# A change to a kernel

A Trainium2 kernel in raw Bass. Each change is traced through the code before it is run; then its result is given, and at the end why.

## The inputs

From the reference program:

~~~python
kernel_name = 'mk_gps_d1_gnn_r8_19b7ab'
~~~

The reference program's inputs, by name, type and shape:

~~~text
x: float32 [2500, 256]
src: int32 [42500]
dst: int32 [42500]
edge_attr_18: float32 [42500, 18]
edge_attr_256: float32 [42500, 256]
edge_attr_54: float32 [42500, 54]
L0_gnn_w_f1a: float32 [54, 64]
L0_gnn_w_f1b: float32 [64, 256]
L0_gnn_w_f2a: float32 [18, 64]
L0_gnn_w_f2b: float32 [64, 256]
L0_gnn_c1_wl: float32 [256, 256]
L0_gnn_c1_bl: float32 [256]
L0_gnn_c1_wr: float32 [256, 256]
L0_gnn_c2_wl: float32 [256, 256]
L0_gnn_c2_bl: float32 [256]
L0_gnn_c2_wr: float32 [256, 256]
L0_gnn_lin1_w: float32 [256, 256]
L0_gnn_lin1_b: float32 [256]
L0_gnn_lin2_w: float32 [256, 256]
L0_gnn_lin2_b: float32 [256]
L0_gnn_cat_w: float32 [512, 256]
L0_gnn_cat_b: float32 [256]
L0_gnn_gn_w: float32 [256]
L0_gnn_gn_b: float32 [256]
L0_gnn_gn_ms: float32 [256]
L0_mix_wq: float32 [256, 256]
L0_mix_bq: float32 [256]
L0_mix_wk: float32 [256, 256]
L0_mix_bk: float32 [256]
L0_mix_wv: float32 [256, 256]
L0_mix_bv: float32 [256]
L0_mix_wo: float32 [256, 256]
L0_mix_bo: float32 [256]
L0_ffn_W_gat: float32 [256, 16]
L0_ffn_att_src: float32 [4, 4]
L0_ffn_att_dst: float32 [4, 4]
L0_ffn_b_gat: float32 [16]
L0_ffn_ln_gamma: float32 [16]
L0_ffn_ln_beta: float32 [16]
L0_ffn_W1: float32 [4, 256, 512]
L0_ffn_b1: float32 [4, 512]
L0_ffn_W2: float32 [4, 512, 256]
L0_ffn_b2: float32 [4, 256]
L0_ffn_edge_index: int32 [2, 131072]
~~~

## The kernel

This version passes the check below. Parts that the changes do not touch are left out, as marked.

~~~python
from contextlib import ExitStack
import numpy as np
import concourse.bass as bass
from concourse import mybir
ALU = mybir.AluOpType
ACT = mybir.ActivationFunctionType
F32 = mybir.dt.float32
BF16 = mybir.dt.bfloat16
I32 = mybir.dt.int32
AX = mybir.AxisListType.X
RMAX = bass.bass_isa.ReduceOp.max
P = 128
N = 2500
C = 256
NB = 125
T = N // NB
NW = 500
NC = N // NW
BW = NW // NB
E1 = 42500
CT = 7
CH = P * CT
NCH = 48
# ... lines 24 to 29 stand in the diff
HEADS, NEXP = 4, 4
HE = HEADS * NEXP
TS = HE + HEADS
TD = 2 * HEADS
# ... lines 34 to 39 stand in the diff
CNT = 52
CCOLS = CNT * ROUNDS
# ... lines 42 to 46 left out
class Steps:
    def __init__(self, eng, sem):
        self.eng, self.sem, self.base, self.k = eng, sem, 0, 0
    def did(self, ins):
        ins.then_inc(self.sem, 1)
        self.k += 1
    def settle(self):
        self.eng.wait_ge(self.sem, self.base + self.k)
    def then(self, ins):
        self.did(ins)
        self.settle()
    def restart(self, base):
        self.base, self.k = base, 0
def build(nc, x, src, dst, ea54, ea256, edges, wf1aT, wf1b, wlrT, lin, catw, vecs,
          wkv, bkv, wq, wo, wgat, atts, attd, bgat, lng, lnb,
          w1, b1, w2, b2, out):
    with ExitStack() as ctx:
        def sb(name, shape, dt=F32):
            return ctx.enter_context(nc.sbuf_tensor(name, shape, dt))
        def sem(name):
            return ctx.enter_context(nc.semaphore(name))
        psum = ctx.enter_context(nc.psum_tensor("psum", [P, 8, 512], F32))
        bank = [psum[:, i, :] for i in range(8)]
        xn_d = nc.dram_tensor("xn_rows", [N, C], F32).ap()
# ... lines 71 to 76 stand in the diff
        ones = sb("ones", [P, P])
        iota = sb("iota", [P, P])
        hmask = sb("hmask", [P, P])
        stats = sb("stats", [P, T, 6])
        mv = sb("mv", [P, T, 2])
# ... lines 82 to 87 stand in the diff
        fbias = sb("fbias", [P, 4])
        srt = sb("srt", [P, 8])
        small = sb("small", [P, 2 * NWIN])
        ared = sb("ared", [P, 2 * NWIN])
        cellf = sb("cellf", [P, 8])
        celli = sb("celli", [P, 8], I32)
# ... lines 94 to 105 left out
        LOW = 20856
        low = sb("low", [P, LOW])
        HIGH = 15400
        high = sb("high", [P, HIGH])
        def cut(buf, off, *shape, dt=None):
            n = int(np.prod(shape))
            v = buf[:, off:off + n]
            if dt is not None:
                v = v.bitcast(dt)
                if dt == BF16:
                    shape = shape[:-1] + (shape[-1] * 2,)
            if len(shape) == 1:
                return v
            names = "abcd"[:len(shape)]
            return v.rearrange(f"p ({' '.join(names)}) -> p {' '.join(names)}",
                               **{c: s for c, s in zip(names[1:], shape[1:])})
# ... lines 122 to 124 left out
        mixT = cut(low, o, 2, N); o += 2 * N
# ... lines 126 to 129 left out
        wf = cut(low, o, C); o += C
        assert o <= LOW
        rows_n = cut(low, 0, T, C)
# ... lines 133 to 150 stand in the diff
        gate = [m[:, :, C:2 * C] for m in msgs]
# ... lines 152 to 159 left out
        HT = cut(high, o, 2, N)
        rows2 = cut(high, o, T, C); o += T * C
# ... lines 162 to 168 left out
        tab = cut(high, o, T, 24); o += T * 24
        td = cut(high, o, T, TD); o += T * TD
# ... lines 171 to 181 left out
        V = cut(high, o, G, TS); o += G * TS
# ... lines 183 to 185 left out
        wg = cut(high, o, 2, 24); o += 48
        attb = cut(high, o, 2 * HE); o += 2 * HE
        mx = cut(high, o, 16); o += 16
# ... lines 189 to 194 stand in the diff
        o = GATS
# ... lines 196 to 213 left out
        assert o <= 4096
# ... lines 215 to 221 stand in the diff
        s_vec = sem("vector_steps")
        s_vec2 = sem("vector_steps_second_half")
        s_mark = sem("waits_passed")
        s_act = sem("scalar_steps")
        s_fold = sem("folds_multiplied")
        s_foldc = sem("folds_copied")
        s_st = sem("stats_ready")
        s_sd = sem("deviation_ready")
        s_xn = sem("rows_normalised")
        s_xnd = sem("rows_stored")
        s_tp = sem("rows_transposed")
# ... lines 233 to 249 stand in the diff
        s_dl = sem("destinations_loaded")
        s_dm = sem("windows_measured")
        s_ar = sem("reduced_over_partitions")
# ... lines 253 to 272 left out
        s_ct = sem("cat_taken")
# ... lines 274 to 279 stand in the diff
        s_w1 = [sem(f"expert_weights_loaded{i}") for i in range(2)]
        s_gl = sem("gat_vectors_loaded")
        s_wg = sem("gat_weights_ready")
        s_tt = sem("tables_multiplied")
# ... lines 284 to 289 stand in the diff
        s_z = sem("logits_ready")
# ... lines 291 to 307 left out
        x_v = x.rearrange("(t p) c -> p t c", p=NB)
# ... lines 309 to 311 left out
        def over(v, *shape):
            return v.unsqueeze(len(shape) - 1).broadcast_to(shape)
# ... lines 314 to 320 stand in the diff
            sp.dma_start(high[0:64, 0:54], wf1aT).then_inc(s_w[0], 16)
            sp.dma_start(high[0:64, 64:64 + C], wf1b).then_inc(s_w[0], 16)
            sp.dma_start(cols[:, 0:2 * CMU], vecs).then_inc(s_w[0], 16)
            sp.dma_start(b1c[:, :], b1).then_inc(s_w[0], 16)
            sp.dma_start(wkv_s, wkv.rearrange("(k p) n -> p k n", p=P)).then_inc(s_w[1], 16)
            sp.dma_start(bkv_s, bkv.partition_broadcast(P)).then_inc(s_w[1], 16)
# ... lines 327 to 350 left out
            sp.dma_start(esrc, edges[0].rearrange("(p c) -> p c", p=P)).then_inc(s_el, 16)
            sp.dma_start(edst, edges[1].rearrange("(p c) -> p c", p=P)).then_inc(s_el, 16)
# ... lines 353 to 359 stand in the diff
            for i, v in enumerate((bgat, lng, lnb)):
                sp.dma_start(bgb[:, HE * i:HE * i + HE], v.partition_broadcast(P)).then_inc(s_gl, 16)
# ... lines 362 to 367 stand in the diff
            sp.dma_start(last[:, 0:TS], tsrc_d[N - 1, :].partition_broadcast(P)).then_inc(s_last, 16)
# ... lines 369 to 382 left out
        def _(pool):
# ... lines 384 to 394 left out
            with pool.Fori(0, npass) as p:
                with pool.Fori(0, NCH // DEPTH) as i:
                    for j in range(DEPTH):
                        pool.wait_ge(s_idx[j], (p * (NCH // DEPTH) + i) * 16 + 16)
                        pool.sem_inc(s_mark, 1)
                        for t in range(CT):
                            pool.indirect_dma_start(
                                gath[j][:, t, :], None, xn_d,
                                bass.IndirectOffsetOnAxis(ap=srci[:, j, t:t + 1], axis=0)).then_inc(s_gath[j], 16)
# ... lines 404 to 410 stand in the diff
                pool.wait_ge(s_ki, r + 1)
                pool.sem_inc(s_mark, 1)
                for t in range(G):
                    pool.indirect_dma_start(GA[:, t, :], None, tsrc_d,
                                            bass.IndirectOffsetOnAxis(ap=sI[:, t:t + 1], axis=0)).then_inc(s_gg, 16)
                    pool.indirect_dma_start(GB[:, t, :], None, tdst_d,
                                            bass.IndirectOffsetOnAxis(ap=dG[:, t:t + 1], axis=0)).then_inc(s_gg, 16)
# ... lines 418 to 422 left out
        def _(pe):
# ... lines 424 to 432 left out
            for b in range(2):
                for mm in range(2):
                    for k in range(2):
                        ins = pe.matmul(bank[5][:, 2 * b + mm:2 * b + mm + 1], linw[:, b, k, P * mm:P * mm + P],
# ... lines 437 to 495 stand in the diff
                pe.wait_ge(s_feat[j % 2], use * 16)
# ... lines 497 to 538 left out
            with pe.Fori(0, NC) as n:
# ... lines 540 to 551 left out
                for mm in range(2):
                    pe.wait_ge(s_ct, n * 2 + (mm + 1))
                    for k in range(4):
# ... lines 555 to 576 stand in the diff
            pe.matmul(bank[7][0:RB, 0:RB], zeros[:, 0:RB], zeros[:, 0:RB], start=True, stop=True,
# ... lines 578 to 618 left out
        def _(act):
# ... lines 620 to 622 left out
            act.sem_inc(s_wcp, 2)
            act.sem_inc(s_acc, 2)
            act.sem_inc(s_wt, 2)
            act.sem_inc(s_sc, 2)
            act.sem_inc(s_cs, 1)
            act.sem_inc(s_yt, 2)
            act.sem_inc(s_y, 2)
            act.sem_inc(s_h2, 4)
# ... lines 631 to 640 stand in the diff
            act.wait_ge(s_fold, 3)
# ... lines 642 to 671 stand in the diff
                with act.Fori(0, NWIN // 2) as i:
                    for w in range(2):
# ... lines 674 to 676 left out
                        act.copy(wsum[w], bank[w]).then_inc(s_wcp, 1)
            act.wait_ge(s_scat, npass * NCH + DEPTH)
            with act.Fori(0, NC) as n:
                act.wait_ge(s_cp, n * 2 + 2)
                for u in range(4):
                    act.wait_ge(s_de, n * 4 + (u + 1))
                    act.activation(L[:, u, :], bank[u][:, 0:NW], ACT.Identity,
                                   bias=fbias[:, u:u + 1]).then_inc(s_da, 1)
# ... lines 685 to 691 stand in the diff
                               accum_out=col(CVAR, mm)).then_inc(s_gs, 1)
# ... lines 693 to 700 stand in the diff
            for e in range(NEXP):
                with act.Fori(0, NC) as n:
                    r = n + e * NC
                    for h in range(2):
                        act.wait_ge(s_y, r * 2 + (h + 1))
                        for mm in range(HM):
                            act.wait_ge(s_h1, r * 8 + (h * 4 + mm + 1))
# ... lines 708 to 716 left out
            act.activation(es[0:NB], es[0:NB], ACT.Exp).then_inc(s_ez, 1)
            act.activation(el[0:NB], el[0:NB], ACT.Exp).then_inc(s_ez, 1)
            act.wait_ge(s_a1, 2)
            act.activation(sd[0:NB, :], sc[0:NB, :, 0], ACT.Sqrt, bias=epsc[0:NB, :]).then_inc(s_ez, 1)
            act.wait_ge(s_a1, 3)
            act.activation(gg[0:NB], gg[0:NB], ACT.Exp).then_inc(s_ez, 1)
        @block.vector
        def _(dve):
# ... lines 725 to 730 stand in the diff
            for g in range(4):
# ... lines 732 to 736 left out
            st.then(dve.tensor_copy(drel[:, :, :], drel[:, :, :].bitcast(I32)))
            st.did(dve.tensor_reduce(small[:, 0:NWIN], drel_w, AX, ALU.min))
# ... lines 739 to 760 stand in the diff
            st.did(TT(drel_w, drel_w, over(ared[:, 0:NWIN], P, NWIN, 2 * CT), ALU.add))
            st.then(TT(small[:, 0:NWIN], ared[:, NWIN:2 * NWIN], ared[:, 0:NWIN], ALU.add))
            st.then(dve.tensor_reduce(cellf[:, 0:1], small[:, 0:NWIN], AX, ALU.max))
# ... lines 764 to 766 left out
            st.did(TS1(basef[:, :], ared[0:1, 0:NWIN], -1.0, None, ALU.mult))
            st.settle()
            dve.tensor_copy(basei[:, :], basef[:, :]).then_inc(s_base, 1)
# ... lines 770 to 786 stand in the diff
            dve.wait_ge(s_kvs, T)
            st.settle()
            for c in range(2):
                st.did(TT(kvbd[:, c, 0, :], bank[6 + c][:, 0:P], hmask[:, :], ALU.mult))
                ins = TS1(kvbd[:, c, 1, :], hmask[:, :], bank[6 + c][:, P:P + 1], None, ALU.mult)
# ... lines 792 to 813 stand in the diff
            halves = (slice(0, 4), slice(4, CT))
            banks = (psum[:, 2:4, :].rearrange("p b (t c) -> p (b t) c", c=C),
                     psum[:, 4:6, :].rearrange("p b (t c) -> p (b t) c", c=C)[:, 0:CT - 4, :])
# ... lines 817 to 857 left out
            v0 = npass * 2 + v0
# ... lines 859 to 874 left out
            dve.wait_ge(s_ar, 2)
# ... lines 876 to 879 left out
            st.then(TS1(cellf[:, 1:3], cellf[:, 1:3], -MAGIC, 1.0, ALU.add, ALU.max))
            st.then(dve.tensor_copy(celli[:, 1:3], cellf[:, 1:3]))
            dve.sem_inc(s_mark, 1)
            srem = dve.value_load(celli[0:1, 1:2], min_val=1, max_val=EC // 8 - SORTS * NC)
            v0 = v0 + st.k
            def sort_step(s):
                st.did(dve.max(srt[:, :], ekey))
                st.settle()
                dve.sem_inc(s_mark, 1)
                st.did(dve.match_replace(ekey, srt[:, :], ekey, 0.0))
                st.then(dve.tensor_copy(kbuf[:, bass.ds(s * 8, 8)], srt[:, :]))
                dve.sem_inc(s_mark, 1)
            with dve.Fori(0, NC) as n:
                st.restart(n * (3 * SORTS) + v0)
                for u in range(4):
                    dve.wait_ge(s_da, n * 4 + (u + 5))
                    STT(L[:, u, :], L[:, u, :], 0.1, L[:, u, :], ALU.mult, ALU.max).then_inc(s_dL, 1)
# ... lines 897 to 911 stand in the diff
            dve.wait_ge(s_gq, 1)
# ... lines 913 to 930 stand in the diff
                    st.did(TT(V.rearrange("p a b -> p (a b)")[:, (2 * i + k) * HE:(2 * i + k + 1) * HE], wg[:, k, 0:HE],
                              attb[:, HE * i:HE * i + HE], ALU.mult))
            st.settle()
            for i in range(2):
                for k in range(2):
                    ins = dve.tensor_reduce(wg[:, k, HE + 4 * i:HE + 4 * i + 4],
                                            V.rearrange("p a b -> p (a b)")[:, (2 * i + k) * HE:(2 * i + k + 1) * HE]
                                            .rearrange("p (h e) -> p h e", h=HEADS), AX, ALU.add)
            ins.then_inc(s_wg, 1)
            dve.memset(zeros, 0.0).then_inc(s_zero, 1)
# ... lines 941 to 951 stand in the diff
            def indices(r):
                st.then(TS1(kI, kbuf[:, bass.ds(r * G, G)], -1.0, None, ALU.add))
# ... lines 954 to 958 left out
                dve.sem_inc(s_ki, 1) if False else None
# ... lines 960 to 991 left out
            v0 = st.k
# ... lines 993 to 1007 left out
            v0 = v0 + ROUNDS * per
# ... lines 1009 to 1013 left out
            v0 = rem * per + v0
# ... lines 1015 to 1116 left out
    out = nc.dram_tensor("out_rows", (N, C), F32, kind="ExternalOutput").ap()
# ... lines 1118 to 1120 left out
~~~

## The check

Each version is built for the chip and then run in the instruction-level simulator with its race detector on. The run must end, and the outputs must be finite and agree with the reference within bounds. A version can fail by a data race, a semaphore race, a deadlock, NaN or inf, wrong values, a read of memory that it has not written, or a refusal by the build. The simulator fills memory that was never written with NaN and refuses most reads of bytes that still belong to an earlier tile.

## Change 1, to the kernel above

~~~diff
--- before.py
+++ after.py
@@ -24,6 +24,7 @@
 WIN = 128
 NWIN = NCH // 2
 DEPTH = 3
+KV = 4
 BODY = 12
 E2 = 131072
 EC = E2 // P
@@ -34,6 +35,7 @@
 G = 6
 HG = 3
 ROUNDS = NC * NEXP
+SAFE = 16.0
 SORTS = 4
 KCAP = EC + 8
 RB = 50
@@ -71,6 +73,7 @@
         tsrc_d = nc.dram_tensor("source_rows", [N, TS], F32).ap()
         tdst_d = nc.dram_tensor("dest_rows", [N, TD], F32).ap()
         agg_d = nc.dram_tensor("counts", [RB, RB], F32).ap()
+        smax_d = nc.dram_tensor("segment_maxima", [N, HEADS], F32).ap()
         x_rows = sb("x_rows", [P, T, C])
         xT = sb("xT", [P, 2, N])
         ident = sb("ident", [P, P])
@@ -82,6 +85,8 @@
         sd = sb("sd", [P, T])
         rs = sb("rs", [P, T])
         epsc = sb("epsc", [P, 1])
+        tinyc = sb("tinyc", [P, 1])
+        gsum = sb("gsum", [P, 2, NC])
         NCOL = 14
         cols = sb("cols", [P, 2 * NCOL])
         b1c = sb("b1c", [P, NEXP * HM])
@@ -133,18 +138,24 @@
         m = T * C
         wkv_s = cut(low, m, 2, 512); m += 1024
         bkv_s = cut(low, m, 512); m += 512
-        kraw = cut(low, m, 2, C); m += 512
-        kexp = cut(low, m, 2, C); m += 512
-        vrow = cut(low, m, 2, 2, P + 1); m += 4 * (P + 1)
+        kraw = cut(low, m, KV, C); m += KV * C
+        kexp = cut(low, m, KV, C); m += KV * C
+        vrow = cut(low, m, KV, 2, P + 1); m += KV * 2 * (P + 1)
         kvbd = cut(low, m, 2, 2, P); m += 512
         assert m <= 4 * HTW
         m = 0
         qraw = cut(low, m, 2, NW); m += 2 * NW
+        qrel = cut(low, m, 2, NW); m += 2 * NW
         qexp = cut(low, m, 2, NW); m += 2 * NW
         nrm = cut(low, m, 2, NW); m += 2 * NW
         att = cut(low, m, 2, NW); m += 2 * NW
         assert m <= T * C
         Y = cut(low, 0, T, NEXP, C)
+        smt = cut(low, 0, N, HEADS)
+        smf = cut(low, 0, N * HEADS)
+        smr = cut(low, N * HEADS, N * HEADS)
+        smo = cut(low, N * HEADS, N)
+        niota = cut(low, N * HEADS + N, N)
         o = 0
         msgs = [cut(high, o + i * CT * 2 * C, CT, 2 * C) for i in range(DEPTH)]; o += DEPTH * CT * 2 * C
         gath = [m[:, :, 0:C] for m in msgs]
@@ -189,6 +200,14 @@
         mall = cut(high, o, 16); o += 16
         GATS = o
         o = 4096
+        ssrc = cut(high, o, EC, dt=I32); o += EC
+        sdst = cut(high, o, EC, dt=I32); o += EC
+        sidx = cut(high, o, 1, dt=I32); o += 1
+        sdf = cut(high, o, 1); o += 1
+        srow = cut(high, o, TS); o += TS
+        srel = cut(high, o, HEADS); o += HEADS
+        smx = cut(high, o, T, HEADS); o += T * HEADS
+        o = 4096
         hid = [cut(high, o + i * HM * HALF, HM, HALF) for i in range(2)]; o += 2 * HM * HALF
         outer = [cut(high, o + i * HG * T * TS, HG, T, TS) for i in range(2)]; o += 2 * HG * T * TS
         assert o <= 4096 + T * C, o
@@ -215,7 +234,7 @@
         def col(i, mm):
             return cols[:, 2 * i + mm:2 * i + mm + 1]
         (CBL1, CBL2, CLB1, CLB2, CCAT, CGW, CGB, CGM, CBQ, CBO, CMU, CA, CBB, CVAR) = range(NCOL)
-        s_x = sem("x_loaded")
+        s_x = [sem(f"x_loaded{g}") for g in range(NC)]
         s_w = [sem(f"weights_loaded{i}") for i in range(3)]
         s_cst = sem("constants_made")
         s_pool = sem("pool_steps")
@@ -233,17 +252,16 @@
         s_tc = sem("transposes_copied")
         s_kv = sem("kv_multiplied")
         s_kvu = sem("kv_taken")
-        s_km = sem("k_clipped")
+        s_km = sem("k_biased")
         s_ke = sem("k_exponent")
         s_pk = sem("k_feature_ready")
         s_kvs = sem("kv_summed")
         s_bd = sem("kv_masked")
         s_q = sem("q_multiplied")
-        s_qr = sem("q_taken")
-        s_qm = sem("q_clipped")
         s_qe = sem("q_exponent")
         s_pq = sem("q_feature_ready")
         s_qn = sem("attention_multiplied")
+        s_nr = sem("normaliser_taken")
         s_at = sem("attention_normalised")
         s_wo = sem("mix_multiplied")
         s_mix = sem("mix_taken")
@@ -274,6 +292,8 @@
         s_gs = sem("graphnorm_squares")
         s_gv = sem("graphnorm_steps")
         s_gq = sem("graphnorm_root")
+        s_gn = sem("graphnorm_applied")
+        s_gc = sem("graphnorm_coefficients")
         s_yT = sem("sum_by_feature_ready")
         s_yb = sem("sum_transposed")
         s_x1 = sem("sum_rows_ready")
@@ -284,6 +304,15 @@
         s_tm = sem("logits_reduced")
         s_tb = sem("tables_ready")
         s_ts = sem("tables_stored")
+        s_wide = sem("span_compared")
+        s_se = sem("slow_edges_loaded")
+        s_sv = sem("slow_vector_steps")
+        s_si = sem("slow_sources_ready")
+        s_sg = sem("slow_sources_gathered")
+        s_sm = sem("slow_maxima_by_partition")
+        s_sr = sem("slow_maxima_reduced")
+        s_sd2 = sem("slow_maxima_stored")
+        s_sl = sem("slow_maxima_loaded")
         s_last = sem("last_source_loaded")
         s_ki = sem("round_indices_ready")
         s_gg = sem("round_gathered")
@@ -314,7 +343,7 @@
         @block.sync
         def _(sp):
             for g in range(NC):
-                sp.dma_start(x_rows[0:NB, BW * g:BW * g + BW, :], x_v[:, BW * g:BW * g + BW, :]).then_inc(s_x, 16)
+                sp.dma_start(x_rows[0:NB, BW * g:BW * g + BW, :], x_v[:, BW * g:BW * g + BW, :]).then_inc(s_x[g], 16)
             sp.dma_start(drel[:, :, :].bitcast(I32), dst.rearrange("c p t -> p c t")).then_inc(s_dl, 16)
             sp.dma_start(wlr, wlrT.rearrange("w (k p) n -> p w k n", p=P)).then_inc(s_w[0], 16)
             sp.dma_start(linw, lin.rearrange("b (k p) n -> p b k n", p=P)).then_inc(s_w[0], 16)
@@ -353,7 +382,7 @@
             for e in range(2):
                 sp.dma_start(W1s[e], w1[e].rearrange("(k p) n -> p k n", p=P)).then_inc(s_w1[e], 16)
                 sp.dma_start(W2s[e], w2[e].rearrange("(k p) n -> p k n", p=P)).then_inc(s_w1[e], 16)
-            sp.wait_ge(s_yT, 1)
+            sp.wait_ge(s_yT, NC)
             sp.dma_start(wg[:, :, 0:HE], wgat.rearrange("(k p) n -> p k n", p=P)).then_inc(s_gl, 16)
             sp.dma_start(attb[:, 0:HE], atts.partition_broadcast(P)).then_inc(s_gl, 16)
             sp.dma_start(attb[:, HE:2 * HE], attd.partition_broadcast(P)).then_inc(s_gl, 16)
@@ -362,6 +391,15 @@
             sp.dma_start(b2b, b2.rearrange("e c -> (e c)").partition_broadcast(P)).then_inc(s_gl, 16)
             sp.wait_ge(s_tb, 1)
             sp.dma_start(tsrc_d.rearrange("(t p) c -> p t c", p=NB), tab[0:NB, :, 0:TS]).then_inc(s_ts, 16)
+            sp.wait_ge(s_wide, 1)
+            wide = sp.value_load(celli[0:1, 3:4], min_val=0, max_val=1)
+            with sp.If(wide):
+                sp.dma_start(ssrc, edges[0].rearrange("(p c) -> p c", p=P)).then_inc(s_se, 16)
+                sp.dma_start(sdst, edges[1].rearrange("(p c) -> p c", p=P)).then_inc(s_se, 16)
+                sp.wait_ge(s_sr, 1)
+                sp.dma_start(smax_d.rearrange("n h -> (n h)").unsqueeze(0), smr[0:1, :]).then_inc(s_sd2, 16)
+                sp.wait_ge(s_sd2, 16)
+                sp.dma_start(smx[0:NB], smax_d.rearrange("(t p) h -> p t h", p=NB)).then_inc(s_sl, 16)
             sp.wait_ge(s_tb, 2)
             sp.dma_start(tdst_d.rearrange("(t p) c -> p t c", p=NB), td[0:NB]).then_inc(s_ts, 16)
             sp.wait_ge(s_ts, 32)
@@ -404,7 +442,18 @@
             pool.wait_ge(s_dm, 2)
             pool.partition_all_reduce(ared[:, 0:1], small[:, 0:1], P, RMAX).then_inc(s_ar, 1)
             pool.wait_ge(s_tm, 1)
-            pool.partition_all_reduce(mall[0:NB, 0:4], mx[0:NB, 0:4], NB, RMAX).then_inc(s_ar, 1)
+            pool.partition_all_reduce(mall[:, 0:8], mx[:, 0:8], P, RMAX).then_inc(s_ar, 1)
+            pool.wait_ge(s_wide, 1)
+            wide = pool.value_load(celli[0:1, 3:4], min_val=0, max_val=1)
+            with pool.If(wide):
+                pool.wait_ge(s_ts, 16)
+                with pool.Fori(0, EC) as c:
+                    pool.wait_ge(s_si, c + 1)
+                    pool.sem_inc(s_mark, 1)
+                    pool.indirect_dma_start(srow, None, tsrc_d,
+                                            bass.IndirectOffsetOnAxis(ap=sidx, axis=0)).then_inc(s_sg, 16)
+                pool.wait_ge(s_sm, 1)
+                pool.partition_all_reduce(smr, smf, P, RMAX).then_inc(s_sr, 1)
             pool.wait_ge(s_ts, 32)
             rem = pool.value_load(celli[0:1, 2:3], min_val=1, max_val=(EC - G * ROUNDS) // G + 1)
             def gathers(r):
@@ -437,59 +486,69 @@
                                         col(CBL1 + b, k), start=(k == 0), stop=(k == 1))
             ins.then_inc(s_fold, 1)
             pe.wait_ge(s_cst, 1)
-            def turn_rows(rows, ready0, used0):
-                for g in range(NC):
-                    pe.wait_ge(s_xn, ready0 + BW * (g + 1))
-                    for k in range(2):
-                        u = used0 + 2 * g + k
-                        if u >= 4:
-                            pe.wait_ge(s_tc, u - 3)
-                        for b in range(BW):
-                            ins = pe.transpose(bank[u % 4][:, NB * b:NB * b + NB],
-                                               rows[0:NB, BW * g + b, P * k:P * k + P], ident[0:NB, 0:NB])
-                        ins.then_inc(s_tp, 1)
+            def turn_rows(rows, g, ready, used, banks):
+                pe.wait_ge(s_xn, ready + BW * (g + 1))
+                for k in range(2):
+                    u = used + 2 * g + k
+                    if 2 * g + k >= len(banks):
+                        pe.wait_ge(s_tc, u - len(banks) + 1)
+                    for b in range(BW):
+                        ins = pe.transpose(banks[(2 * g + k) % len(banks)][:, NB * b:NB * b + NB],
+                                           rows[0:NB, BW * g + b, P * k:P * k + P], ident[0:NB, 0:NB])
+                    ins.then_inc(s_tp, 1)
             pe.wait_ge(s_foldc, 2)
-            turn_rows(rows_n, 0, 0)
+            for g in range(NC):
+                turn_rows(rows_n, g, 0, 0, bank[0:4])
             pe.wait_ge(s_w[1], 16 * 5)
             def kv_sum(t):
                 pe.wait_ge(s_pk, t + 1)
                 for c in range(2):
-                    ins = pe.matmul(bank[6 + c][:, 0:P + 1], kraw[0:NB, t % 2, P * c:P * c + P],
-                                    vrow[0:NB, t % 2, c, :], start=(t == 0), stop=(t == T - 1))
+                    ins = pe.matmul(bank[6 + c][:, 0:P + 1], kexp[0:NB, t % KV, P * c:P * c + P],
+                                    vrow[0:NB, t % KV, c, :], start=(t == 0), stop=(t == T - 1))
                 ins.then_inc(s_kvs, 1)
+            pe.wait_ge(s_foldc, 3)
             for t in range(T):
-                pe.wait_ge(s_tc, 2 * (t // BW) + 2)
-                if t >= 2:
-                    pe.wait_ge(s_kvu, t - 1)
-                else:
-                    pe.wait_ge(s_foldc, 3)
+                pe.wait_ge(s_tc, 2 * NC if t >= 2 else 2)
+                if t >= KV:
+                    pe.wait_ge(s_kvu, t - KV + 1)
                 for k in range(2):
-                    ins = pe.matmul(bank[4 + t % 2][0:NB, :], xT[:, k, NB * t:NB * t + NB], wkv_s[:, k, :],
+                    ins = pe.matmul(bank[(4, 5, 2, 3)[t % KV]][0:NB, :], xT[:, k, NB * t:NB * t + NB], wkv_s[:, k, :],
                                     start=(k == 0), stop=(k == 1))
                 ins.then_inc(s_kv, 1)
-                if t >= 1:
-                    kv_sum(t - 1)
+                if t >= 2:
+                    kv_sum(t - 2)
+            kv_sum(T - 2)
             kv_sum(T - 1)
-            pe.wait_ge(s_tc, 2 * NC)
-            with pe.Fori(0, NC) as n:
+            def queries(n):
                 for c in range(2):
                     for k in range(2):
                         ins = pe.matmul(bank[c][:, 0:NW], wq_s[:, k, P * c:P * c + P], xT[:, k, bass.ds(n * NW, NW)],
                                         start=(k == 0), stop=(k == 1))
                     ins.then_inc(s_q, 1)
-                pe.wait_ge(s_bd, 1)
+            def attend(n):
                 for c in range(2):
-                    pe.wait_ge(s_pq, n * 2 + c + 1)
+                    pe.wait_ge(s_pq, n * 2 + (c + 1))
+                    pe.wait_ge(s_at, n * 2 + (c + 1))
                     pe.matmul(bank[2 + 2 * c][:, 0:NW], kvbd[:, c, 0, :], qraw[:, c, :], start=True, stop=True)
                     pe.matmul(bank[3 + 2 * c][:, 0:NW], kvbd[:, c, 1, :], qraw[:, c, :],
                               start=True, stop=True).then_inc(s_qn, 1)
-                pe.wait_ge(s_at, n * 2 + 2)
+            def mix(n):
+                pe.wait_ge(s_at, n * 2 + 4)
+                pe.wait_ge(s_mix, n * 2 + 2)
                 for mm in range(2):
                     for k in range(2):
                         ins = pe.matmul(bank[6 + mm][:, 0:NW], wo_s[:, k, P * mm:P * mm + P], att[:, k, :],
                                         start=(k == 0), stop=(k == 1))
                     ins.then_inc(s_wo, 1)
-            pe.wait_ge(s_mix, 2 * NC)
+            queries(0)
+            pe.wait_ge(s_bd, 1)
+            with pe.Fori(0, NC - 1) as n:
+                attend(n)
+                queries(n + 1)
+                mix(n)
+            attend(NC - 1)
+            mix(NC - 1)
+            pe.wait_ge(s_mix, 2 * NC + 2)
             pe.wait_ge(s_base, 1)
             npass = pe.value_load(celli[0:1, 0:1], min_val=1, max_val=N // WIN + 1)
             def filters(q, use, j):
@@ -555,22 +614,33 @@
                         ins = pe.matmul(bank[4 + mm][:, 0:NW], cat[:, k, P * mm:P * mm + P], L[:, k, :],
                                         start=(k == 0), stop=(k == 3))
                     ins.then_inc(s_cp, 1)
-            pe.wait_ge(s_yT, 1)
-            for t in range(T):
-                if t >= 4:
-                    pe.wait_ge(s_x1, t - 3)
-                for k in range(2):
-                    ins = pe.transpose(bank[t % 4][0:NB, P * k:P * k + P], mixT[:, k, NB * t:NB * t + NB], ident[:, :])
-                ins.then_inc(s_yb, 1)
-            pe.wait_ge(s_x1, T)
-            turn_rows(rows2, T, 2 * NC)
-            pe.wait_ge(s_tc, 4 * NC)
-            pe.wait_ge(s_wg, 1)
-            for t in range(T):
-                for k in range(2):
-                    ins = pe.matmul(bank[4][0:NB, 24 * t:24 * t + 24], xT[:, k, NB * t:NB * t + NB], wg[:, k, :],
-                                    start=(k == 0), stop=(k == 1))
-            ins.then_inc(s_tt, 1)
+            def turn_back(g):
+                pe.wait_ge(s_yT, g + 1)
+                for t in range(BW * g, BW * g + BW):
+                    if t >= 4:
+                        pe.wait_ge(s_x1, t - 3)
+                    for k in range(2):
+                        ins = pe.transpose(bank[t % 4][0:NB, P * k:P * k + P], mixT[:, k, NB * t:NB * t + NB],
+                                           ident[:, :])
+                    ins.then_inc(s_yb, 1)
+            def table(g):
+                pe.wait_ge(s_tc, 2 * NC + 2 * g + 2)
+                for t in range(BW * g, BW * g + BW):
+                    for k in range(2):
+                        ins = pe.matmul(bank[4][0:NB, 24 * t:24 * t + 24], xT[:, k, NB * t:NB * t + NB], wg[:, k, :],
+                                        start=(k == 0), stop=(k == 1))
+                return ins
+            pe.wait_ge(s_ct, 2 * NC + 2)
+            turn_back(0)
+            for g in range(1, NC + 1):
+                if g < NC:
+                    turn_back(g)
+                turn_rows(rows2, g - 1, T, 2 * NC, bank[5:8])
+                if g == 1:
+                    pe.wait_ge(s_wg, 1)
+                else:
+                    table(g - 2)
+            table(NC - 1).then_inc(s_tt, 1)
             pe.wait_ge(s_zero, 1)
             pe.matmul(bank[6][0:NB, 0:T * TS], zeros[:, 0:NB], zeros[:, 0:T * TS], start=True, stop=True,
                       skip_group_check=True)
@@ -631,10 +701,13 @@
             act.sem_inc(s_da, 4)
             act.sem_inc(s_ct, 2)
             act.sem_inc(s_cp, 2)
-            act.sem_inc(s_qn, 2)
-            def deviation(k):
-                act.wait_ge(s_st, k)
-                act.activation(sd[0:NB, :], mv[0:NB, :, 1], ACT.Sqrt, bias=epsc[0:NB, :]).then_inc(s_sd, 1)
+            act.sem_inc(s_at, 2)
+            act.sem_inc(s_mix, 2)
+            act.sem_inc(s_nr, 2)
+            def deviation(k, g):
+                b = slice(BW * g, BW * g + BW)
+                act.wait_ge(s_st, NC * k + g + 1)
+                act.activation(sd[0:NB, b], mv[0:NB, b, 1], ACT.Sqrt, bias=epsc[0:NB, :]).then_inc(s_sd, 1)
             act.wait_ge(s_fold, 1)
             act.wait_ge(s_fz, 1)
             act.copy(wf[0:54, :], bank[0][0:54, 0:C]).then_inc(s_foldc, 1)
@@ -642,30 +715,48 @@
             for w in range(4):
                 ins = act.copy(fw[:, w, :, :].rearrange("p a b -> p (a b)"), bank[1 + w])
             ins.then_inc(s_foldc, 1)
-            deviation(1)
-            def turned(used0):
-                for g in range(NC):
-                    for k in range(2):
-                        u = used0 + 2 * g + k
-                        act.wait_ge(s_tp, u + 1)
-                        act.copy(xT[:, k, NW * g:NW * g + NW], bank[u % 4][:, 0:NW]).then_inc(s_tc, 1)
-            turned(0)
+            def turned(g, used, banks):
+                for k in range(2):
+                    act.wait_ge(s_tp, used + 2 * g + k + 1)
+                    act.copy(xT[:, k, NW * g:NW * g + NW],
+                             banks[(2 * g + k) % len(banks)][:, 0:NW]).then_inc(s_tc, 1)
+            deviation(0, 0)
+            for g in range(NC):
+                if g + 1 < NC:
+                    deviation(0, g + 1)
+                turned(g, 0, bank[0:4])
             for t in range(T):
                 act.wait_ge(s_km, t + 1)
-                act.activation(kexp[0:NB, t % 2, :], kexp[0:NB, t % 2, :], ACT.Exp).then_inc(s_ke, 1)
+                act.activation(kexp[0:NB, t % KV, :], kraw[0:NB, t % KV, :], ACT.Exp)
+                act.activation(kraw[0:NB, t % KV, :], kraw[0:NB, t % KV, :], ACT.Relu).then_inc(s_ke, 1)
             act.wait_ge(s_xnd, 16 * NC)
-            with act.Fori(0, NC) as n:
-                act.wait_ge(s_qn, n * 2 + 2)
+            def query_parts(n):
                 for c in range(2):
                     act.wait_ge(s_q, n * 2 + (c + 1))
-                    act.activation(qraw[:, c, :], bank[c][:, 0:NW], ACT.Identity, bias=col(CBQ, c)).then_inc(s_qr, 1)
+                    act.wait_ge(s_pq, n * 2 + c)
+                    act.activation(qexp[:, c, :], bank[c][:, 0:NW], ACT.Exp, bias=col(CBQ, c))
+                    act.activation(qrel[:, c, :], bank[c][:, 0:NW], ACT.Relu, bias=col(CBQ, c)).then_inc(s_qe, 1)
+            def normaliser(n):
                 for c in range(2):
-                    act.wait_ge(s_qm, n * 2 + (c + 1))
-                    act.activation(qexp[:, c, :], qexp[:, c, :], ACT.Exp).then_inc(s_qe, 1)
+                    act.wait_ge(s_qn, n * 2 + (c + 1))
+                    act.wait_ge(s_at, n * 2 + (c + 1))
+                    act.activation(nrm[:, c, :], bank[3 + 2 * c][:, 0:NW], ACT.Identity,
+                                   bias=tinyc[:, :]).then_inc(s_nr, 1)
+            def mixed(n):
                 for mm in range(2):
                     act.wait_ge(s_wo, n * 2 + (mm + 1))
                     act.activation(mixT[:, mm, bass.ds(n * NW, NW)], bank[6 + mm][:, 0:NW], ACT.Identity,
                                    bias=col(CBO, mm)).then_inc(s_mix, 1)
+            for c in range(2):
+                act.wait_ge(s_q, c + 1)
+                act.activation(qexp[:, c, :], bank[c][:, 0:NW], ACT.Exp, bias=col(CBQ, c))
+                act.activation(qrel[:, c, :], bank[c][:, 0:NW], ACT.Relu, bias=col(CBQ, c)).then_inc(s_qe, 1)
+            with act.Fori(0, NC - 1) as n:
+                normaliser(n)
+                query_parts(n + 1)
+                mixed(n)
+            normaliser(NC - 1)
+            mixed(NC - 1)
             act.wait_ge(s_base, 1)
             npass = act.value_load(celli[0:1, 0:1], min_val=1, max_val=N // WIN + 1)
             with act.Fori(0, npass) as p:
@@ -685,7 +776,7 @@
                 for mm in range(2):
                     act.wait_ge(s_cp, n * 2 + (mm + 3))
                     act.activation(HT[:, mm, bass.ds(n * NW, NW)], bank[4 + mm][:, 0:NW], ACT.Identity,
-                                   bias=col(CCAT, mm)).then_inc(s_ct, 1)
+                                   bias=col(CCAT, mm), accum_out=gsum[:, mm, bass.ds(n, 1)]).then_inc(s_ct, 1)
             act.wait_ge(s_gv, 1)
             for mm in range(2):
                 act.activation(hT[:, mm, 0:N], HT[:, mm, :], ACT.Square, bias=col(CMU, mm),
@@ -693,8 +784,17 @@
             act.wait_ge(s_gs, 2)
             act.activation(cols[:, 2 * CVAR:2 * CVAR + 2], cols[:, 2 * CVAR:2 * CVAR + 2], ACT.Sqrt,
                            bias=epsc[:, :], scale=1.0 / N).then_inc(s_gq, 1)
-            deviation(2)
-            turned(2 * NC)
+            act.wait_ge(s_gc, 1)
+            for g in range(NC):
+                for mm in range(2):
+                    v = HT[:, mm, NW * g:NW * g + NW]
+                    ins = act.activation(v, v, ACT.Identity, bias=col(CBB, mm), scale=col(CA, mm))
+                ins.then_inc(s_gn, 1)
+            deviation(1, 0)
+            for g in range(NC):
+                if g + 1 < NC:
+                    deviation(1, g + 1)
+                turned(g, 2 * NC, bank[5:8])
             def exponents(r):
                 act.wait_ge(s_z, r + 1)
                 act.activation(ez, z, ACT.Exp).then_inc(s_ez, 1)
@@ -725,6 +825,7 @@
             st = Steps(dve, s_vec)
             TT, TS1, STT = dve.tensor_tensor, dve.tensor_scalar, dve.scalar_tensor_tensor
             st.did(dve.memset(epsc[:, :], EPS))
+            st.did(dve.memset(tinyc[:, :], 1e-6))
             st.did(dve.memset(hmask[:, :], 0.0))
             st.did(dve.memset(vrow[:, :, :, P:P + 1], 1.0))
             st.settle()
@@ -739,22 +840,26 @@
             dve.tensor_reduce(small[:, NWIN:2 * NWIN], drel_w, AX, ALU.max)
             st.settle()
             dve.tensor_scalar(small[:, 0:NWIN], small[:, 0:NWIN], -1.0, None, ALU.mult).then_inc(s_dm, 1)
-            def normalise(rows, out_rows, k):
-                for t in range(T):
-                    if k == 0:
-                        dve.wait_ge(s_x, 16 * (t // BW + 1)) if t % BW == 0 and False else None
+            def measure(rows, g):
+                for t in range(BW * g, BW * g + BW):
                     st.did(dve.bn_stats(stats[0:NB, t, :], rows[0:NB, t, :]))
                 st.settle()
-                for t in range(T):
+                for t in range(BW * g, BW * g + BW):
                     ins = dve.bn_aggr(mv[0:NB, t, :], stats[0:NB, t, :])
                 ins.then_inc(s_st, 1)
-                dve.wait_ge(s_sd, k + 1)
-                st.then(dve.reciprocal(rs[0:NB, :], sd[0:NB, :]))
-                for t in range(T):
+            def normalise(rows, out_rows, k, g):
+                b = slice(BW * g, BW * g + BW)
+                dve.wait_ge(s_sd, NC * k + g + 1)
+                st.then(dve.reciprocal(rs[0:NB, b], sd[0:NB, b]))
+                for t in range(BW * g, BW * g + BW):
                     TS1(out_rows[0:NB, t, :], rows[0:NB, t, :], mv[0:NB, t, 0:1], rs[0:NB, t:t + 1],
                         ALU.subtract, ALU.mult).then_inc(s_xn, 1)
-            dve.wait_ge(s_x, 16 * NC)
-            normalise(x_rows, rows_n, 0)
+            for g in range(NC):
+                dve.wait_ge(s_x[g], 16)
+                measure(x_rows, g)
+                if g:
+                    normalise(x_rows, rows_n, 0, g - 1)
+            normalise(x_rows, rows_n, 0, NC - 1)
             dve.wait_ge(s_fold, 3)
             TT(fbias[:, :], bank[5][:, 0:4], cols[:, 2 * CLB1:2 * CLB1 + 4], ALU.add).then_inc(s_foldc, 1)
             dve.wait_ge(s_ar, 1)
@@ -770,17 +875,16 @@
             dve.wait_ge(s_w[1], 16 * 5)
             def key_map(t):
                 dve.wait_ge(s_ke, t + 1)
-                STT(kraw[0:NB, t % 2, :], kraw[0:NB, t % 2, :], 0.0, kexp[0:NB, t % 2, :],
-                    ALU.max, ALU.add).then_inc(s_pk, 1)
+                STT(kexp[0:NB, t % KV, :], kexp[0:NB, t % KV, :], 1.0, kraw[0:NB, t % KV, :],
+                    ALU.min, ALU.add).then_inc(s_pk, 1)
             for t in range(T):
                 dve.wait_ge(s_kv, t + 1)
-                if t >= 2:
-                    dve.wait_ge(s_kvs, t - 1)
-                st.did(TT(kraw[0:NB, t % 2, :], bank[4 + t % 2][0:NB, 0:C], bkv_s[0:NB, 0:C], ALU.add))
-                TT(vrow[0:NB, t % 2, :, 0:P], bank[4 + t % 2][0:NB, C:2 * C].rearrange("p (c n) -> p c n", c=2),
+                if t >= KV:
+                    dve.wait_ge(s_kvs, t - KV + 1)
+                i = (4, 5, 2, 3)[t % KV]
+                TT(kraw[0:NB, t % KV, :], bank[i][0:NB, 0:C], bkv_s[0:NB, 0:C], ALU.add).then_inc(s_km, 1)
+                TT(vrow[0:NB, t % KV, :, 0:P], bank[i][0:NB, C:2 * C].rearrange("p (c n) -> p c n", c=2),
                    bkv_s[0:NB, C:2 * C].rearrange("p (c n) -> p c n", c=2), ALU.add).then_inc(s_kvu, 1)
-                st.settle()
-                TS1(kexp[0:NB, t % 2, :], kraw[0:NB, t % 2, :], 0.0, None, ALU.min).then_inc(s_km, 1)
                 if t >= 1:
                     key_map(t - 1)
             key_map(T - 1)
@@ -792,22 +896,30 @@
             ins.then_inc(s_bd, 1)
             dve.wait_ge(s_xnd, 16 * NC)
             v0 = st.k
-            with dve.Fori(0, NC) as n:
-                st.restart(n * 4 + v0)
-                for c in range(2):
-                    dve.wait_ge(s_qr, n * 2 + (c + 1))
-                    TS1(qexp[:, c, :], qraw[:, c, :], 0.0, None, ALU.min).then_inc(s_qm, 1)
+            def query_map(n):
                 for c in range(2):
                     dve.wait_ge(s_qe, n * 2 + (c + 1))
-                    STT(qraw[:, c, :], qraw[:, c, :], 0.0, qexp[:, c, :], ALU.max, ALU.add).then_inc(s_pq, 1)
+                    STT(qraw[:, c, :], qexp[:, c, :], 1.0, qrel[:, c, :], ALU.min, ALU.add).then_inc(s_pq, 1)
+            def normalised(n):
+                st.restart(n * 2 + v0)
                 for c in range(2):
-                    dve.wait_ge(s_qn, n * 2 + (c + 3))
-                    st.then(TS1(nrm[:, c, :], bank[3 + 2 * c][:, 0:NW], 1e-6, None, ALU.add))
+                    dve.wait_ge(s_nr, n * 2 + (c + 3))
                     st.then(dve.reciprocal(nrm[:, c, :], nrm[:, c, :]))
+                    dve.wait_ge(s_wo, n * 2)
                     TT(att[:, c, :], bank[2 + 2 * c][:, 0:NW], nrm[:, c, :], ALU.mult).then_inc(s_at, 1)
-            st.restart(v0 + 4 * NC)
+            query_map(0)
+            st.restart(v0)
+            for c in range(2):
+                dve.wait_ge(s_nr, c + 3)
+                st.then(dve.reciprocal(nrm[:, c, :], nrm[:, c, :]))
+                TT(att[:, c, :], bank[2 + 2 * c][:, 0:NW], nrm[:, c, :], ALU.mult).then_inc(s_at, 1)
+            with dve.Fori(1, NC) as n:
+                dve.wait_ge(s_qn, n * 2)
+                query_map(n)
+                normalised(n)
+            st.restart(v0 + 2 * NC)
             npass = dve.value_load(celli[0:1, 0:1], min_val=1, max_val=N // WIN + 1)
-            dve.wait_ge(s_mix, 2 * NC)
+            dve.wait_ge(s_mix, 2 * NC + 2)
             st.then(dve.memset(low[:, 0:4 * HTW], 0.0))
             dve.wait_ge(s_cst, 2)
             v0 = st.base + st.k
@@ -897,15 +1009,9 @@
                 for s in range(SORTS):
                     sort_step(n * SORTS + s)
             v0 = v0 + 3 * SORTS * NC
-            with dve.Fori(0, srem) as s:
-                st.restart(s * 3 + v0)
-                sort_step(s + SORTS * NC)
-            st.restart(srem * 3 + v0)
-            st.settle()
-            dve.sem_inc(s_mark, 1)
-            st = Steps(dve, s_vec2)
+            sk, st = st, Steps(dve, s_vec2)
             dve.wait_ge(s_ct, 2 * NC + 2)
-            st.then(dve.tensor_reduce(cols[:, 2 * CA:2 * CA + 2], HT, AX, ALU.add))
+            st.then(dve.tensor_reduce(cols[:, 2 * CA:2 * CA + 2], gsum[:, :, :], AX, ALU.add))
             STT(cols[:, 2 * CMU:2 * CMU + 2], cols[:, 2 * CA:2 * CA + 2], -1.0 / N, cols[:, 2 * CGM:2 * CGM + 2],
                 ALU.mult, ALU.mult).then_inc(s_gv, 1)
             dve.wait_ge(s_gv, 1)
@@ -913,18 +1019,29 @@
             st.then(dve.reciprocal(cols[:, 2 * CA:2 * CA + 2], cols[:, 2 * CVAR:2 * CVAR + 2]))
             st.then(TT(cols[:, 2 * CA:2 * CA + 2], cols[:, 2 * CA:2 * CA + 2], cols[:, 2 * CGW:2 * CGW + 2], ALU.mult))
             st.then(TT(cols[:, 2 * CBB:2 * CBB + 2], cols[:, 2 * CA:2 * CA + 2], cols[:, 2 * CMU:2 * CMU + 2], ALU.mult))
-            st.then(TT(cols[:, 2 * CBB:2 * CBB + 2], cols[:, 2 * CBB:2 * CBB + 2], cols[:, 2 * CGB:2 * CGB + 2], ALU.add))
-            for mm in range(2):
-                st.did(TS1(HT[:, mm, :], HT[:, mm, :], col(CA, mm), col(CBB, mm), ALU.mult, ALU.add))
-            st.settle()
-            dve.wait_ge(s_mix, 2 * NC)
-            TT(mixT, HT, mixT, ALU.add).then_inc(s_yT, 1)
-            for t in range(T):
-                dve.wait_ge(s_yb, t + 1)
-                TT(x_rows[0:NB, t, :], bank[t % 4][0:NB, 0:C], x_rows[0:NB, t, :], ALU.add).then_inc(s_x1, 1)
-            dve.wait_ge(s_x1, T)
-            dve.wait_ge(s_yT, 1)
-            normalise(x_rows, rows2, 1)
+            TT(cols[:, 2 * CBB:2 * CBB + 2], cols[:, 2 * CBB:2 * CBB + 2], cols[:, 2 * CGB:2 * CGB + 2],
+               ALU.add).then_inc(s_gc, 1)
+            for g in range(NC):
+                dve.wait_ge(s_gn, g + 1)
+                v = slice(NW * g, NW * g + NW)
+                TT(mixT[:, :, v], HT[:, :, v], mixT[:, :, v], ALU.add).then_inc(s_yT, 1)
+            for g in range(NC):
+                for t in range(BW * g, BW * g + BW):
+                    dve.wait_ge(s_yb, t + 1)
+                    TT(x_rows[0:NB, t, :], bank[t % 4][0:NB, 0:C], x_rows[0:NB, t, :], ALU.add).then_inc(s_x1, 1)
+                dve.wait_ge(s_x1, BW * (g + 1))
+                measure(x_rows, g)
+                if g == 0:
+                    dve.wait_ge(s_yT, NC)
+                if g:
+                    normalise(x_rows, rows2, 1, g - 1)
+            normalise(x_rows, rows2, 1, NC - 1)
+            with dve.Fori(0, srem) as s:
+                sk.restart(s * 3 + v0)
+                sort_step(s + SORTS * NC)
+            sk.restart(srem * 3 + v0)
+            sk.settle()
+            dve.sem_inc(s_mark, 1)
             dve.wait_ge(s_gl, 16 * 7)
             for i in range(2):
                 for k in range(2):
@@ -941,11 +1058,49 @@
             dve.wait_ge(s_tt, 1)
             dve.tensor_copy(tab[0:NB], bank[4][0:NB, 0:24 * T].rearrange("p (t c) -> p t c", t=T)).then_inc(s_tb, 1)
             dve.wait_ge(s_tb, 1)
-            dve.tensor_reduce(mx[0:NB, 0:4], tab[0:NB, :, HE:TS].rearrange("p t h -> p h t"), AX, ALU.max).then_inc(s_tm, 1)
+            st.then(dve.memset(mx, -3e38))
+            st.did(dve.tensor_reduce(mx[0:NB, 0:4], tab[0:NB, :, HE:TS].rearrange("p t h -> p h t"), AX, ALU.max))
+            st.then(dve.tensor_reduce(mx[0:NB, 4:8], tab[0:NB, :, HE:TS].rearrange("p t h -> p h t"), AX, ALU.min))
+            TS1(mx[0:NB, 4:8], mx[0:NB, 4:8], -1.0, None, ALU.mult).then_inc(s_tm, 1)
             st.did(dve.tensor_copy(td[0:NB, :, 0:4], tab[0:NB, :, TS:24]))
             dve.wait_ge(s_ar, 3)
             st.then(TT(td[0:NB, :, 4:8], tab[0:NB, :, TS:24],
                        mall[0:NB, 0:4].unsqueeze(1).broadcast_to((NB, T, 4)), ALU.add))
+            st.then(TT(mx[:, 8:12], mall[:, 0:4], mall[:, 4:8], ALU.add))
+            st.then(dve.tensor_reduce(cellf[:, 3:4], mx[:, 8:12], AX, ALU.max))
+            st.then(TS1(cellf[:, 3:4], cellf[:, 3:4], SAFE, None, ALU.is_gt))
+            dve.tensor_copy(celli[:, 3:4], cellf[:, 3:4]).then_inc(s_wide, 1)
+            dve.wait_ge(s_wide, 1)
+            dve.sem_inc(s_mark, 1)
+            wide = dve.value_load(celli[0:1, 3:4], min_val=0, max_val=1)
+            with dve.If(wide):
+                sv = Steps(dve, s_sv)
+                sv.did(dve.memset(smf, 0.0))
+                sv.did(dve.tensor_scalar(niota[:, 0:P], iota[:, :], 0.0, None, ALU.add))
+                sv.settle()
+                for b in range(1, -(-N // P)):
+                    w = min(P, N - P * b)
+                    sv.did(TS1(niota[:, P * b:P * b + w], iota[:, 0:w], float(P * b), None, ALU.add))
+                dve.wait_ge(s_se, 32)
+                sv.settle()
+                with dve.Fori(0, EC) as c:
+                    sv.restart(c * (4 + 2 * HEADS) + (1 + -(-N // P)))
+                    sv.settle()
+                    sv.did(dve.tensor_copy(sdf, sdst[:, bass.ds(c, 1)]))
+                    sv.then(dve.tensor_copy(srel[:, 0:1], ssrc[:, bass.ds(c, 1)]))
+                    sv.then(TS1(srel[:, 0:1], srel[:, 0:1], float(N - 1), None, ALU.min))
+                    dve.tensor_copy(sidx, srel[:, 0:1]).then_inc(s_si, 1)
+                    dve.wait_ge(s_sg, c * 16 + 16)
+                    sv.then(TT(srel, srow[:, HE:TS], mall[:, 4:8], ALU.add))
+                    for h in range(HEADS):
+                        sv.then(TS1(smo, niota, sdf, srel[:, h:h + 1], ALU.is_equal, ALU.mult))
+                        sv.then(TT(smt[:, :, h], smt[:, :, h], smo, ALU.max))
+                dve.sem_inc(s_sm, 1)
+                dve.wait_ge(s_sl, 16)
+                sv.restart(EC * (4 + 2 * HEADS) + (1 + -(-N // P)))
+                sv.then(TT(smx[0:NB], smx[0:NB], mall[0:NB, 4:8].unsqueeze(1).broadcast_to((NB, T, 4)), ALU.subtract))
+                sv.then(TT(smx[0:NB], smx[0:NB], tab[0:NB, :, HE:TS], ALU.max))
+                sv.then(TT(td[0:NB, :, 4:8], tab[0:NB, :, TS:24], smx[0:NB], ALU.add))
             STT(td[0:NB, :, 4:8], td[0:NB, :, 4:8], 0.2, td[0:NB, :, 4:8], ALU.mult, ALU.max).then_inc(s_tb, 1)
             dve.wait_ge(s_tb, 2)
             rem = dve.value_load(celli[0:1, 2:3], min_val=1, max_val=(EC - G * ROUNDS) // G + 1)
~~~

### Trace

1. Hunks in the order of the diff.
 - Constants KV=4 and SAFE=16.0. DRAM `smax_d`. Small tensors `tinyc` [P,1] and `gsum` [P,2,5].
 - `low`: `kraw`, `kexp`, `vrow` go from 2 to 4 slots; `qrel` is new; `smt`, `smf`, `smr`, `smo`, `niota` are new views.
 - `high` from 4096: `ssrc`, `sdst`, `sidx`, `sdf`, `srow`, `srel`, `smx`.
 - Semaphores: `s_x` becomes five; `s_qr`, `s_qm` go; `s_nr`, `s_gn`, `s_gc`, `s_wide` and the slow-path ones come.
 - sync: x loads per group, `s_yT` waited to NC, a conditional block on `celli[0:1, 3:4]`.
 - pool: all-reduce of `mx[:, 0:8]`, a conditional gather loop.
 - PE: `turn_rows` per group, key/value banks 4,5,2,3, pipelined queries, `turn_back` and `table`, banks 5 to 7 for the second turn.
 - act: three pre-increments, `deviation` per group, Exp and Relu from PSUM, normaliser bias, accumulators into `gsum`, the affine step on `HT`.
 - DVE: `measure`/`normalise` per group, `key_map`, `query_map`, `normalised`, graphnorm from `gsum`, the `srem` sort loop moved after the second normalisation with `sk, st = st, Steps(dve, s_vec2)`, then the span test and slow path.

2. Space. `tinyc` adds 4 bytes and `gsum` 40 bytes per partition. In `low` the key area starts at 5120 and adds 1024+512+1024+1024+1032+512 = 5128, ending at 10248; the bound is `assert m <= 4 * HTW`, and HTW is left out. The query area is 5 times 0 to 1000 floats (`qraw`, `qrel`, `qexp`, `nrm`, `att`): 5000 <= 5120. `smr` ends at 20000 of 20856.

3. Is a key slot reused too early? For t=4 PE waits `s_kvu` >= 1 (bank 4 taken), and the bias add of `kraw` on that queue precedes it. DVE waits `s_kvs` >= 1 before writing slot 0. Banks 2 and 3 are first used at t=2 after `s_tc` >= 10, so every transpose has been evacuated. act runs Exp of `kraw` into `kexp`, then Relu in place; ScalarE is strict FIFO by the Trainium skill's PSUM material, and `s_ke` sits on the second. At t=19 the sums of 18 and 19 follow. This closes on `if t >= KV:`.

4. Query pipeline, n=0. act pre-increments `s_at`, `s_mix`, `s_nr` by 2. PE `attend(0)` waits `s_pq` 1 and `s_at` 1, both met; `s_qn` becomes 1, then 2. act's normaliser needs `s_qn` 1 and `s_at` 1, giving `s_nr` 3. DVE waits `s_nr` c+3, takes the reciprocal, writes `att`, and `s_at` goes to 3, then 4. `mix(0)` needs `s_at` 4 and `s_mix` 2.
 Trip n=1: `query_map(1)` waits `s_qn` 2 before rewriting `qraw`; `att` is rewritten after `s_wo` 2; banks 2 to 5 are rewritten after `s_at` 3 and 4. Does `query_parts(n + 1)` hang at c=1? It needs `s_pq` 2n+3, which `query_map(n+1)` gives at c=0 from `s_qe` 2n+3, already posted. At the last trip, n=4, PE runs `attend(4)` and `mix(4)` outside the loop, and the final wait `s_mix` 2*NC+2 = 12 counts 2+10.
 DVE counts: one `then` per c, so 2 per trip, matching `restart(n * 2 + v0)` and the final `v0 + 2 * NC`. Closed.

5. First normalisation: `measure(g)` gives `s_st` g+1, `deviation(0, g)` waits g+1, `normalise` waits `s_sd` g+1. Second round: NC+g+1 on both. DVE measures g before normalising g-1, and act does `deviation(g+1)` before `turned(g)`, so `s_sd` never waits on a transpose. No cycle is found.

6. Second turn: PE waits `s_ct` 12 before using banks 0 to 3. `turn_back(g)` waits `s_yT` g+1 and `s_x1` t-3. `turn_rows(rows2, g-1, ...)` needs `s_xn` 20+4g, which DVE gives after measuring group g, and that needs `turn_back(g)`, issued before it. With three banks, use u waits `s_tc` u-2. `s_wg` is waited at g=1, after `turn_rows` of group 0; `s_wg` comes on DVE only after all the normalising and after the moved sort loop. By then DVE has needed `turn_back(1)` to `turn_back(4)`. Does PE stop first? At g=1 PE has issued `turn_back(0)` and `turn_back(1)`, then waits `s_wg` before `turn_back(2)`.

7. Following that question: DVE's loop at g=2 does `dve.wait_ge(s_yb, t + 1)` for t = 8, that is `s_yb` >= 9 (BW is 4). PE has posted 8 when it reaches `pe.wait_ge(s_wg, 1)`. DVE posts `s_wg` only at `ins.then_inc(s_wg, 1)`, printed after the group loop, the last `normalise`, the sort loop and the `s_gl` wait. So PE waits for `s_wg`, and DVE waits for `s_yb` 9. Neither line is conditional, and no other printed line increments `s_wg`. This is a cycle on every schedule.

8. The moved sort loop, a second place. `sort_step` is a closure that uses the name `st`; after `sk, st = st, Steps(dve, s_vec2)` its `did` and `settle` go to `s_vec2`. The loop body restarts only `sk`, so `s_vec` gains nothing. Afterwards `sk.restart(srem * 3 + v0)` and `sk.settle()` wait for `s_vec` >= v0 + 3*srem, while `s_vec` stands at v0 and srem is at least 1. That wait is never met either. If srem is 2 or more, the second trip's waits on `s_vec2` are already met, so `match_replace` could read `srt` before `max` ends; that race lies behind the hang of step 7.

9. Slow path counts: before the loop 1+1+19 = 21 = 1+20. Per trip: 3 steps, the add, then 2 per head, 12 = 4+2*4. They agree. The gather waits `s_ts` 16 and each trip waits `s_sg` 16(c+1). `mx` is filled with -3e38 on all partitions before the reduce over P. These lie beyond the hang.

10. Weighing. Steps 3 to 5 close. Step 7 is certain and is met first: PE at `s_wg` with `s_yb` at 8, DVE at `s_yb` 9. Step 8 gives a second certain hang further on, through the rebinding of `st`. The forecast is a deadlock.

Verdict before the run: it deadlocks (chance of passing: 2 in 100).

### Result

The version deadlocked.

~~~text
DeadlockException: Deadlock detected!
simulate(): machine quiescent with 29 timeline(s) still parked — deadlock:
  core 0 I-1890: parked on SemWait { wait: SyncWait { sync_type: semaphore, id: 179, ant_name: Some("gat_weights_ready"), wait_mode: sem_ge_imm, wait_value: Some(1), wait_reg: None }, receive_overhead_ns: 12 }
  core 0 I-279: parked on SemWait { wait: SyncWait { sync_type: semaphore, id: 182, ant_name: Some("tables_ready"), wait_mode: sem_ge_imm, wait_value: Some(1), wait_reg: None }, receive_overhead_ns: 0 }
  core 0 I-3045: parked on SemWait { wait: SyncWait { sync_type: semaphore, id: 116, ant_name: Some("stats_ready"), wait_mode: sem_ge_imm, wait_value: Some(8), wait_reg: None }, receive_overhead_ns: 8 }
  core 0 I-440: parked on SemWait { wait: SyncWait { sync_type: semaphore, id: 181, ant_name: Some("logits_reduced"), wait_mode: sem_ge_imm, wait_value: Some(1), wait_reg: None }, receive_overhead_ns: 35 }
[cut]
~~~

## Trying a fix

Step 7 found this: I-1890 waits for `gat_weights_ready` 1 with `s_yb` at 8, and I-3045 waits for `stats_ready` 8, group 2 of `deviation(1, g)`. The listing is cut. Step 8's rebound `st` is mended too.

~~~diff
--- before.py
+++ after.py
@@ -637,9 +637,8 @@
                     turn_back(g)
                 turn_rows(rows2, g - 1, T, 2 * NC, bank[5:8])
-                if g == 1:
-                    pe.wait_ge(s_wg, 1)
-                else:
-                    table(g - 2)
-            table(NC - 1).then_inc(s_tt, 1)
+            pe.wait_ge(s_wg, 1)
+            for g in range(NC):
+                ins = table(g)
+            ins.then_inc(s_tt, 1)
             pe.wait_ge(s_zero, 1)
             pe.matmul(bank[6][0:NB, 0:T * TS], zeros[:, 0:NB], zeros[:, 0:T * TS], start=True, stop=True,
@@ -1037,10 +1036,12 @@
                     normalise(x_rows, rows2, 1, g - 1)
             normalise(x_rows, rows2, 1, NC - 1)
+            sh, st = st, sk
             with dve.Fori(0, srem) as s:
-                sk.restart(s * 3 + v0)
+                st.restart(s * 3 + v0)
                 sort_step(s + SORTS * NC)
-            sk.restart(srem * 3 + v0)
-            sk.settle()
+            st.restart(srem * 3 + v0)
+            st.settle()
             dve.sem_inc(s_mark, 1)
+            st = sh
             dve.wait_ge(s_gl, 16 * 7)
             for i in range(2):
~~~

PE now issues every `turn_back` and `turn_rows` before it waits for `s_wg`, so DVE can reach that increment. With `st` bound to `sk` over the sort loop, its three steps per trip land on `s_vec`, and `st = sh` restores the second count. Bank 4 is untouched by the turns. The remaining risk is the moved sort meeting the loads issued after `s_yT` in a left-out layout, and the untested span test. Chance of passing: 77 in 100.

The patched version passed the check.

The run confirms that both hunks together leave no hang; neither was run alone, and the patched version was not run on a chip. The value 8 of `s_yb` is step 7's count; the printed part of the listing shows neither it nor DVE's wait for 9. The patch cures the cycle. It gives up the change's interleaving: `table(g - 2)` no longer stands between the turns. Another place to mend is the vector engine, by moving the `s_gl` wait and the steps up to `ins.then_inc(s_wg, 1)` ahead of its wait for `s_yb` 9. That would write `V` before the sort loop and the last normalising, and whether those bytes are free then rests on layout lines that are left out. The rebound `st` would still need its own mend.

## Why change 1 failed

The rule: each engine takes its waits in program order, and an unmet wait blocks what that engine has after it. A wait may therefore stand only after the work that its producer still needs from the waiting engine. Before the change `pe.wait_ge(s_wg, 1)` stood after the transposes of all T steps and the whole second `turn_rows`.

The second fault follows from Python's closures: `sort_step` looks up `st` when it is called. Before the change the `srem` loop ran before `st = Steps(dve, s_vec2)`.

A chip running the failing program would hang as well, since the waits are unconditional.

The trace in hindsight. The forecast was right. Steps 6 and 7 decided it. Step 5 is false in "`s_sd` never waits on a transpose": on act, `deviation(0, 2)` follows `turned(0)`, which waits for `s_tp` 1 and 2, and in the second round `measure` reads rows that need `s_yb`. Step 4 says of `s_pq` 1 "both met"; of this pipeline's semaphores the printed lines of act pre-increment only `s_at`, `s_mix` and `s_nr`, and `s_pq` comes from `query_map(0)`. Step 3 leans on FIFO order for Exp before Relu's increment; no run on a chip settles that. The second fault of step 8 is absent from the patched version, which binds `st` to `sk` over the sort loop; the hang it would cause was never reached in the failing run.

To carry over. When a change interleaves group loops across engines, check for each one-off wait placed inside one loop whether its producer stands after the partner's whole loop, and count what the partner still needs from later groups. When a step counter is rebound, check which object an earlier closure now uses.
